# A change to a kernel

A Trainium2 kernel in raw Bass. Each change is traced through the code before it is run; then its result is given, and at the end why.

## The inputs

From the reference program:

~~~python
kernel_name = 'mk_gnn_resnorm_d2_gnn_r8_f70c3b'
~~~

The reference program's inputs, by name, type and shape:

~~~text
x: float32 [1250, 512]
src: int32 [21250]
dst: int32 [21250]
node_vec1: float32 [1250, 1]
L0_gnn_W1: float32 [512, 1024]
L0_gnn_b1: float32 [1024]
L0_gnn_W2: float32 [1024, 512]
L0_gnn_b2: float32 [512]
L0_gnn_eps: float32 [1]
L1_gnn_f_w1: float32 [64, 16]
L1_gnn_f_b1: float32 [16]
L1_gnn_f_w2: float32 [16, 16]
L1_gnn_f_b2: float32 [16]
L1_gnn_s1_w: float32 [4, 16, 512]
L1_gnn_s1_b: float32 [4, 512]
L1_gnn_b1_w: float32 [4, 16, 512]
L1_gnn_b1_b: float32 [4, 512]
L1_gnn_wq: float32 [4, 512, 512]
L1_gnn_bq: float32 [4, 512]
L1_gnn_wk: float32 [4, 512, 512]
L1_gnn_bk: float32 [4, 512]
L1_gnn_wv: float32 [4, 512, 512]
L1_gnn_bv: float32 [4, 512]
L1_gnn_wo: float32 [4, 512, 512]
L1_gnn_bo: float32 [4, 512]
L1_gnn_s2_w: float32 [4, 16, 512]
L1_gnn_s2_b: float32 [4, 512]
L1_gnn_b2_w: float32 [4, 16, 512]
L1_gnn_b2_b: float32 [4, 512]
L1_gnn_m_w1: float32 [4, 512, 512]
L1_gnn_m_b1: float32 [4, 512]
L1_gnn_m_w2: float32 [4, 512, 512]
L1_gnn_m_b2: float32 [4, 512]
~~~

## The kernel

This version passes the check below. Parts that the changes do not touch are left out, as marked.

~~~python
from contextlib import ExitStack
import numpy as np
import concourse.bass as bass
from concourse import mybir
ALU = mybir.AluOpType
ACT = mybir.ActivationFunctionType
AX = mybir.AxisListType
F32 = mybir.dt.float32
F32R = mybir.dt.float32r
BF16 = mybir.dt.bfloat16
F16 = mybir.dt.float16
I32 = mybir.dt.int32
P = 128
N = 1250
D = 512
E = 21250
H1 = 1024
L = 4
H = 4
KD = D // P
NT = -(-N // P)
NP = NT * P
ET = 125
NE = E // ET
HOT = 4
NEP = 2 * NE + 4
NOTHING = -1e30
LOWEST = -1e29
EPS = 1e-5
BANK = 512
ROUND = 12582912.0
TWO_PI = (6.28125, 0.0019353071693331003, 1.0253131677018246e-11)
GROUPS = [(0, 512), (512, 512), (1024, N - 1024)]
TILES_OF = [range(0, 4), range(4, 8), range(8, NT)]
NG = NT // 2
UNITS = [(g, h, s) for g in range(NG) for h in range(H) for s in range(2)]
def rows(t):
    return min(P, N - t * P)
ON_SCALAR = ("XT", "H", "M1", "T", "K")
ON_VECTOR = ("NB", "C1", "C2", "Y", "WO", "FS", "FB", "T", "M2", "Q", "K", "V")
STEPS = ("W", "OS", "QP", "N0", "SIN", "EXP", "AV", "S0")
MASK_PLACE = (0, 1, 2, 3, 0, 2, 3, 0, 2, 3)
HALVES = (range(0, NT // 2), range(NT // 2, NT))
def after(jobs, job, step):
    n = jobs.index(job) + 1
    return jobs[:n] + [step] + jobs[n:]
def l0_jobs():
    jobs = [("XT", t, 0) for t in range(NT)]
    jobs += [("NB", m, g) for g in range(3) for m in range(KD)]
    jobs += [("H", m, g) for g in range(3) for m in range(H1 // P)]
    for job, step in ((("H", 0, 2), "C2"), (("H", 1, 1), "C1")):
        for g in (2, 1, 0):
            jobs = after(jobs, job, (step, g, 0))
    jobs = after(jobs, ("H", 7, 0), ("SIN", 0, 0))
    jobs = after(jobs, ("H", 3, 1), ("EXP", 0, 0))
    return jobs
# ... lines 57 to 76 left out
def wo_m1_jobs():
    jobs = after(turned_and_dense("WO", "M1", "M1"), ("WO", 0, 0), ("AV", 0, 0))
    jobs = [("OS", t, 0) for t in range(2)] + jobs
    for t in range(2, NT):
        jobs.insert(jobs.index(("WO", t - 2, 0)), ("OS", t, 0))
    return after(jobs, ("M1", 1, 1), ("W", "M2", 0))
def qkv_jobs(product):
    jobs = turned_and_dense(product, "Q", "Q")
    jobs = after(jobs, ("Q", 1, 1), ("W", "K", 0))
    jobs += [("K", m, g) for g in range(3) for m in range(KD)]
    jobs = after(jobs, ("K", KD - 1, 1), ("W", "V", 0))
    jobs += [("V", t, 0) for t in range(NT)]
    jobs = after(jobs, ("V", NT - 3, 0), ("S0", 0, 0))
    for gh in range(2):
        jobs = after(jobs, ("V", 2 + gh, 0), ("QP", gh, 0))
    return jobs
def m2_last_jobs():
    return [("M2", t, 0) for t in range(NT)]
class Counts:
    def __init__(self, jobs, before=None):
        self.jobs, self.products, self.before = jobs, [], before
# ... lines 98 to 114 left out
    def eight_before(self, n):
        if n >= 8:
            return self.products[n - 8], self
        if self.before:
            return self.before.products[n - 8], self.before
        return None, self
class Now:
    def __init__(self, made, act, dve, block):
        self.made, self.act, self.dve, self.block = made, act, dve, block
def gnn_kernel(nc, x_in, src, dst, noise, W1, b1, W2, b2, eps0, f_w1, f_b1, f_w2, f_b2, s1_w, s1_b,
# ... lines 125 to 134 left out
    U = len(UNITS)
    GH = NG * H
    def now(i, eng=None):
        values = [i * per[n] + start[n] for n in range(3)]
        if eng is not None:
            values = [eng.snap(value) for value in values]
        return Now(*values, i)
    def y_stats(t):
        return 2 * t
    def n0_stats(t):
        return 2 * t + 1
    zero_now = Now(0, 0, 0, -1)
    last = now(L - 1)
    W_IN_BLOCK = {"WO": 3, "M1": 4, "M2": 5, "Q": 6, "K": 7, "V": 8}
    def w_index(kind, block):
        return 6 * block + W_IN_BLOCK[kind]
    def w_parts(kind, block):
        return (6 + KD - 1) * block + W_IN_BLOCK[kind] + 1 + (KD - 1) * (W_IN_BLOCK[kind] >= W_IN_BLOCK["WO"])
    def w_place(kind):
        return (W_IN_BLOCK[kind] + 1) % 2
    def w_loads(kind, block):
        c = W_IN_BLOCK[kind]
        return 3 * block + ((c + 1) // 2 if c % 2 else c // 2 + 1)
    x_spill = nc.dram_tensor("x_spill", (NT * P, D), F32, kind="Internal").ap()
    rec_dram = nc.dram_tensor("rec_dram", (4, 2 * P), F32, kind="Internal").ap()
    x_first = nc.dram_tensor("x_first", (NT * P, D), F32, kind="Internal").ap()
    mask_dram = nc.dram_tensor("mask_dram", (NT, P, NP), F32, kind="Internal").ap()
    with ExitStack() as ctx:
        def sb(name, shape, dt=F32):
            return ctx.enter_context(nc.sbuf_tensor(name, shape, dt))
        def sem(name):
            return ctx.enter_context(nc.semaphore(name))
# ... lines 167 to 175 left out
        small = sb("small", [P, 2, 4])
        rec = sb("rec", [P, 4, 2])
        eps1 = sb("eps1", [P, 1])
        table = sb("table", [1, NT + 1], I32)
# ... lines 180 to 182 left out
        SLAB = [("x", 20480), ("v_low", 5120), ("cond", 5024), ("q", 20480), ("kh", 40960), ("v", 20480), ("yp", 40960), ("q_parts", 4096),
                ("w", 32768), ("y", 6144), ("film", 4096), ("film_raw", 4096), ("row_bias", 6144)]
        base = -(-nc.sbuf_base // 32) * 32
        sb("slab", [P, sum(n for _, n in SLAB) // 4 + 8])
        offset = {}
        for name, size in SLAB:
            offset[name] = base
            base += size
        def at(part, plus, name, shape, dt=F32):
            return nc.alloc_sbuf_tensor_at(name, shape, dt, offset=offset[part] + plus)
# ... lines 193 to 208 left out
        s_first = at("x", 0, "s_first", [P, NP])
        rep = at("row_bias", 0, "rep", [P, 4, 2 * P])
        def s_of(u):
            n = u % 2
            return s[0:rows(n + 2 * UNITS[u][0]), n * NP:(n + 1) * NP] if u else s_first[:]
        def masked_of(u):
            n = u % 2
            return masked_s[0:rows(n + 2 * UNITS[u][0]), n, :] if u else s_first[:]
        def turn_bank(half, R):
            return ps_flat[:, (3 + 2 * half) * BANK:(3 + 2 * half) * BANK + NT // 2 * P].rearrange("p (t r) -> p t r", r=P)[:, :, 0:R]
        def sums(gh, wd):
            return ps[:, 7, gh % 2 * 2 * P:gh % 2 * 2 * P + wd]
        def turned_places(gh, half):
            first = HALVES[half][0]
            return slice(first + half * (gh % 2) * (NT // 2), first + half * (gh % 2) * (NT // 2) + NT // 2)
        y = at("y", 0, "y", [P, 3, D])
        film = at("film", 0, "film", [96, 2 * D], F32R)
        film_raw = at("film_raw", 0, "film_raw_t", [96, 2 * D])
        row_bias = at("row_bias", 0, "row_bias_t", [P, 3, D])
        relu_out = at("v", 0, "relu_out", [P, 2, D])
        counts = at("kh", 0, "counts", [P, NT, NP])
        phase = at("yp", 20480, "phase", [64, 2, N])
        xT = at("q", 0, "xT", [P, KD, N])
        x_high = at("w", 0, "x_high", [P, NT, D], F32R)
        x_low = at("x", 0, "x_low", [P, NT, D], F32R)
        mask_out = at("yp", 20480, "mask_out", [P, 2, NP])
        mask_log = at("yp", 30720, "mask_log", [P, 2, NP])
        hidden = at("kh", 0, "hidden", [P, H1 // P, N])
        w1_l0 = at("w", 20480, "w1_l0", [P, KD, H1])
        w2_l0 = at("w", 0, "w2_l0", [P, H1 // P, D])
        x1 = at("v", 0, "x1", [P, NT, D])
        iota_n = at("yp", 0, "iota_n", [P, NP], F16)
        hot = at("yp", 2560, "hot", [P, HOT, NP + P], BF16)
        idx_rows = at("yp", 14848, "idx_rows", [P, 4, ET], I32)
        idx_f = at("yp", 16896, "idx_f", [P, 4, ET])
        span = at("yp", 18944, "span", [P, 4, NT])
        tl = at("yp", 19200, "tl", [NT, 2, NE])
        tl_iota = at("yp", 20608, "tl_iota", [NT, NE])
        tl_i32 = at("yp", 21504, "tl_i32", [NT, NE], I32)
        parts = at("yp", 24896, "parts", [1, 3, NT])
        most = at("yp", 25024, "most", [1, 1])
        spans = at("yp", 24832, "spans", [P, 4])
        bounds = at("yp", 24576, "bounds", [NT, 4])
        edge_of = at("yp", 24640, "edge_of", [NT, 2])
        edge_of_i = at("yp", 24672, "edge_of_i", [NT, 2], I32)
        earlier = at("yp", 24704, "earlier", [NT, NT])
        rel = at("v", 0, "rel", [NT, 3, NE])
        emb = at("v", 0, "emb", [64, KD, N])
        edge = at("film", 0, "edge", [ET, 2, NEP])
        minus_dst = at("v", 10240, "minus_dst", [ET, NEP])
        dst_gap = at("v", 12288, "dst_gap", [ET, 2, P])
        f_mats = at("q_parts", 0, "f_mats", [64, 32])
        ps = ctx.enter_context(nc.psum_tensor("ps", [P, 8, BANK], F32))
        ps_flat = ps[:].rearrange("p b c -> p (b c)")
        idx_in, x_in_s, small_in, noise_in = sem("idx_in"), sem("x_loaded"), sem("small_in"), sem("noise_in")
        w1_in, w2_in, b2_in = sem("w1_in"), sem("w2_in"), sem("b2_in")
        consts = sem("consts")
        idx_t, tiles_s = sem("idx_transposed"), sem("edge_tables")
        bounds_ready, bounds_turned = sem("bounds_ready"), sem("bounds_turned")
        dv = sem("dve_step")
        hot_ready, hot_used = sem("hot_ready"), sem("hot_used")
        gap_ready, dst_hot_ready, minus_dst_ready = sem("dst_gap_ready"), sem("dst_hot_ready"), sem("minus_dst_ready")
        counts_out = sem("counts_out")
        cond_dve, cond_act = sem("cond_dve"), sem("cond_act")
        made = sem("product_made")
        act_out, dve_out = sem("copied_by_scalar"), sem("copied_by_vector")
        stat_s, mv_ready, rstd_ready, ve_s, biased = (
            sem("stats_made"), sem("mean_var_ready"), sem("rstd_ready"), sem("ve"), sem("bias_added"))
        x_high_done, x_split, x_whole = sem("x_high"), sem("x_split"), sem("x_whole_again")
        l0_twice, l0_ready = sem("x_twice"), sem("l0_normed")
        mask_ln, mask_dve, mask_ready, mask_saved = sem("mask_ln"), sem("mask_dve"), sem("mask_ready"), [sem(f"mask_saved_{n}") for n in range(2)]
        mask_in = [sem(f"mask_in_{n}") for n in range(4)]
        padded, tails_clear = sem("padding_cleared"), sem("tails_clear")
        w_in = [sem("w_in_first"), sem("w_in_second")]
        w_high, w_ready = sem("w_high"), sem("w_ready")
        bqk_in, mb1_in, film_in = sem("bq_bk_in"), sem("m_b1_in"), sem("film_in")
        bv_in, bo_in, mb2_in = sem("bv_in"), sem("bo_in"), sem("m_b2_in")
        film_hi, film_ready = sem("film_high"), sem("film_ready")
        q_high, q_ready = sem("q_high"), sem("q_ready")
        o_high, o_ready = sem("o_high"), sem("o_ready")
        h_high, h_ready = sem("h_high"), sem("h_ready")
        scored, masked, negm_s, exp_done = sem("scored"), sem("masked"), sem("neg_max"), sem("exp_done")
        den_s, rec_ready, rec_saved, rep_in, scaled = sem("denominator"), sem("reciprocal"), sem("reciprocal_saved"), sem("reciprocal_spread"), sem("head_scaled")
        v_high, v_ready = sem("v_high"), sem("v_ready")
        x_spilled, x_back = sem("x_spilled"), [sem(f"x_back_{t}") for t in range(NT)]
        turned, p_high, p_ready, summed, head_out = sem("turned"), sem("weights_high"), sem("weights_ready"), sem("summed"), sem("head_out")
        x1_saved, x1_in, x1_late, added, y_out, out_s = sem("x1_saved"), sem("x1_in"), sem("x1_late"), sem("x1_added"), sem("y_out"), sem("out_written")
        passed = sem("passed_waits")
        block = ctx.enter_context(nc.Block())
        EXACT = 4096
        CONSTS = 12
        QUADS_AT, BEFORE_AT = 2 ** 8, 2 ** 14
        TILES_DONE = 13
        def all_edge_tiles(engine):
            found = []
            for j in range(0, NT, 4):
                n = min(4, NT - j)
                _, packed = nc.values_load_multi_w_load_instructions(table[0:1, j:j + n], engines=(engine,), min_val=0,
                                                                     max_val=2 ** 24 - 1)
                found += packed
            return found
        def edge_tiles(eng, packed):
            first = eng.snap(packed & (QUADS_AT - 1)).with_bounds(min_val=0, max_val=NE - 1)
            quads = eng.snap((packed >> 8) & (BEFORE_AT // QUADS_AT - 1)).with_bounds(min_val=1, max_val=NE // HOT + 1)
            before = eng.snap(packed >> 14).with_bounds(min_val=0, max_val=NT * (NE // HOT + 1))
            return first, quads, before
        @block.sync
        def _(sp):
            for a, ind in enumerate((src, dst)):
                r = ind.rearrange("(t e) -> t e", e=ET)
                sp.dma_start(idx_rows[:, 2 * a, :], r[0:P]).then_inc(idx_in, 16)
                sp.dma_start(idx_rows[0:NE - P, 2 * a + 1, :], r[P:NE]).then_inc(idx_in, 16)
            sp.dma_start(x[:, 0:NT - 1, :], x_in[0:(NT - 1) * P].rearrange("(t p) d -> p t d", p=P)).then_inc(x_in_s, 16)
            sp.dma_start(x[0:rows(NT - 1), NT - 1, :], x_in[(NT - 1) * P:N]).then_inc(x_in_s, 16)
            sp.dma_start(f_mats[0:64, 0:16], f_w1[:, :]).then_inc(small_in, 16)
            sp.dma_start(f_mats[0:16, 16:32], f_w2[:, :]).then_inc(small_in, 16)
            sp.dma_start(f_bias[:, 0:1], f_b1.rearrange("(p o) -> p o", o=1)).then_inc(small_in, 16)
            sp.dma_start(f_bias[:, 1:2], f_b2.rearrange("(p o) -> p o", o=1)).then_inc(small_in, 16)
            sp.dma_start(eps1[:], eps0.rearrange("(o n) -> o n", o=1).broadcast_to([P, 1])).then_inc(small_in, 16)
            sp.dma_start(l0_bias[:], b1.rearrange("(m p) -> p m", p=P), allow_slow_non_contiguous=True).then_inc(small_in, 16)
            sp.dma_start(w1_l0[:], W1.rearrange("(k p) n -> p k n", p=P)).then_inc(w1_in, 16)
            sp.dma_start(row_bias[:, 2, :], b2.rearrange("(o n) -> o n", o=1).broadcast_to([P, D])).then_inc(b2_in, 16)
            def load_col(n, b, i, s_):
                sp.dma_start(col_bias[:, n, :], b[i].rearrange("(m p) -> p m", p=P),
                             allow_slow_non_contiguous=True).then_inc(s_, 16)
            def load_row(n, b, i, s_):
                sp.dma_start(row_bias[:, n, :], b[bass.ds(i, 1)].broadcast_to([P, D])).then_inc(s_, 16)
            def load_film(i, sw, sb_, bw, bb):
                for c, (wt, bt) in enumerate(((sw, sb_), (bw, bb))):
                    for r in range(3):
                        sp.dma_start(film_raw[32 * r:32 * r + 16, c * D:(c + 1) * D], wt[i]).then_inc(film_in, 16)
                        sp.dma_start(film_raw[32 * r + 16:32 * r + 17, c * D:(c + 1) * D], bt[bass.ds(i, 1)]).then_inc(film_in, 16)
            def load_w(kind, wt, i):
                p = w_place(kind)
                sp.dma_start(w_raw[:, p, 1, :, :], wt[i].rearrange("(k p) n -> p k n", p=P)).then_inc(w_in[p], 16)
            load_col(0, bq, 0, bqk_in)
            load_col(1, bk, 0, bqk_in)
            load_col(2, m_b1, 0, mb1_in)
            load_row(0, bv, 0, bv_in)
            load_row(1, bo, 0, bo_in)
            for t in range(NT):
                sp.wait_ge(mask_ready, t + 1)
                sp.dma_start(mask_dram[t], mask_out[:, t % 2, :]).then_inc(mask_saved[t % 2], 16)
            for n in range(2):
                sp.wait_ge(mask_saved[n], 16 * NT // 2)
            sp.dma_start(phase[0:32, 0, :], noise.rearrange("n o -> o n").broadcast_to([32, N])).then_inc(noise_in, 16)
            sp.wait_ge(padded, 2)
            load_film(0, s1_w, s1_b, b1_w, b1_b)
            sp.wait_ge(x_whole, NT)
            sp.dma_start(w2_l0[:], W2.rearrange("(k p) n -> p k n", p=P)).then_inc(w2_in, 16)
            sp.wait_ge(made, l0.end[0])
            load_w("Q", wq, 0)
            sp.wait_ge(l0_twice, 2 * NT)
            load_row(2, m_b2, 0, mb2_in)
            for t in range(NT):
                sp.wait_ge(l0_ready, t + 1)
                sp.dma_start(x_first[t * P:t * P + rows(t)], x[0:rows(t), t, :]).then_inc(x1_saved, 16)
            load_w("K", wk, 0)
            def load_mask(t):
                sp.dma_start(masks[MASK_PLACE[t]][:], mask_dram[t]).then_inc(mask_in[MASK_PLACE[t]], 16)
            def spill_x(i):
                for t in range(NT):
                    sp.wait_ge(biased, i * 2 * NT + t + 1)
                    sp.dma_start(x_spill[t * P:t * P + rows(t)], x[0:rows(t), t, :]).then_inc(x_spilled, 16)
            def reload_x(t):
                sp.dma_start(x[0:rows(t), t, :], x_spill[t * P:t * P + rows(t)]).then_inc(x_back[t], 16)
            def attention_loads(jl, c, i):
                sp.wait_ge(made, c.made + jl.made["Q", KD - 1, 2])
                load_w("V", wv, i)
                load_mask(0)
                sp.wait_ge(made, c.made + jl.made["K", KD - 1, 2])
                load_w("WO", wo, i)
                load_mask(1)
            spill_x(0)
            attention_loads(qkv0, zero_now, 0)
            def spread_reciprocals(gh, i):
                sizes = [rows(2 * (gh // H) + k) for k in range(2)]
                sp.wait_ge(rec_ready, i * U + 2 * gh + 2)
                for k, R in enumerate(sizes):
                    sp.dma_start(rec_dram[gh % 4, k * P:k * P + R].rearrange("(p o) -> p o", o=1),
                                 rec[0:R, gh % 4, k:k + 1]).then_inc(rec_saved, 16)
                sp.wait_ge(rec_saved, (i * GH + gh + 1) * 32)
                wd = sum(sizes)
                sp.dma_start(rep[:, gh % 4, 0:wd], rec_dram[gh % 4:gh % 4 + 1, 0:wd].broadcast_to([P, wd])).then_inc(rep_in, 16)
            def block_loads(c, more):
                i = c.block
                sp.wait_ge(film_ready, 2 * i + 1)
                load_film(i, s2_w, s2_b, b2_w, b2_b)
                sp.wait_ge(made, c.made)
                for t in range(2, 4):
                    load_mask(t)
                for gh in range(GH):
                    spread_reciprocals(gh, i)
                    if gh == 0:
                        reload_x(0)
                        reload_x(1)
                    for t in range(4, NT):
                        old = max(n for n in range(t) if MASK_PLACE[n] == MASK_PLACE[t])
                        last_use = UNITS.index((old // 2, H - 1, old % 2))
                        if last_use // 2 == gh:
                            sp.wait_ge(masked, i * U + last_use + 1)
                            load_mask(t)
                sp.wait_ge(turned, i * U + U)
                load_w("M1", m_w1, i)
                sp.wait_ge(head_out, i * GH + GH)
                for t in range(2, NT):
                    reload_x(t)
                if more:
                    sp.wait_ge(scaled, i * GH + GH)
                    sp.wait_ge(biased, i * 2 * NT + NT)
                    load_row(0, bv, i + 1, bv_in)
                    load_row(1, bo, i + 1, bo_in)
                    load_col(0, bq, i + 1, bqk_in)
                    load_col(1, bk, i + 1, bqk_in)
                    sp.wait_ge(film_ready, 2 * i + 2)
                    load_film(i + 1, s1_w, s1_b, b1_w, b1_b)
                sp.wait_ge(made, c.made + wo_m1.made["WO", NT - 1, 0])
                load_w("M2", m_w2, i)
                if more:
                    sp.wait_ge(made, c.made + wo_m1.made["M1", KD - 1, 2])
                    load_w("Q", wq, i + 1)
                    sp.wait_ge(biased, i * 2 * NT + 2 * NT)
                    sp.wait_ge(h_ready, (i + 1) * 3 * KD)
                    load_row(2, m_b2, i + 1, mb2_in)
                    load_col(2, m_b1, i + 1, mb1_in)
                    sp.wait_ge(made, c.made + m2_qkv.made["M2", NT - 1, 0])
                    load_w("K", wk, i + 1)
                    spill_x(i + 1)
                    attention_loads(m2_qkv, c, i + 1)
            with sp.Fori(0, L - 1) as i:
                block_loads(now(i, sp), True)
            block_loads(last, False)
            sp.wait_ge(x1_saved, 16 * NT)
            for t in (*range(2, NT), 0, 1):
                if t == 2:
                    sp.wait_ge(summed, L * GH)
                elif t == 0:
                    sp.wait_ge(h_ready, L * 3 * KD)
                sp.dma_start(x1[0:rows(t), t, :], x_first[t * P:t * P + rows(t)]).then_inc(x1_in if t >= 2 else x1_late, 16)
            for t in range(NT):
                sp.wait_ge(y_out, t + 1)
                sp.dma_start(out[t * P:t * P + rows(t)], x[0:rows(t), t, :]).then_inc(out_s, 16)
            sp.wait_ge(out_s, 16 * NT)
        @block.gpsimd
        def _(pool):
            nc.gpsimd.memset(ident[:], 0.0).then_inc(consts, 1)
            nc.gpsimd.memset(half[:], -0.5).then_inc(consts, 1)
            nc.gpsimd.memset(edge[:, 0, :], -1.0).then_inc(consts, 1)
            nc.gpsimd.memset(edge[:, 1, :], -1.0).then_inc(consts, 1)
            pool.wait_ge(consts, 4)
            nc.gpsimd.affine_select(out=ident_r[:], in_=ident[:], compare_op=ALU.not_equal, fill=1.0, base=0,
                                    pattern=[[-1, P]], channel_multiplier=1).then_inc(consts, 1)
            nc.gpsimd.iota(iota_n[:], [[1, NP]], base=0, channel_multiplier=0,
                           allow_small_or_imprecise_dtypes=True).then_inc(consts, 1)
            nc.gpsimd.iota(tl_i32[:], [[1, NE]], base=0, channel_multiplier=0).then_inc(consts, 1)
            nc.gpsimd.iota(edge_of_i[:], [[P, 2]], base=0, channel_multiplier=P).then_inc(consts, 1)
            nc.gpsimd.memset(earlier[:], 1.0).then_inc(consts, 1)
            pool.wait_ge(consts, CONSTS - 3)
            nc.gpsimd.affine_select(out=earlier[:], in_=earlier[:], compare_op=ALU.is_gt, fill=0.0, base=0,
                                    pattern=[[1, NT]], channel_multiplier=-1).then_inc(consts, 1)
            nc.gpsimd.memset(minus_one[:], -1.0).then_inc(consts, 1)
            nc.gpsimd.iota(freq[:, 0:1].bitcast(I32), [[0, 1]], base=1, channel_multiplier=1).then_inc(consts, 1)
            def rstd_of(t, n):
                R = rows(t)
                pool.wait_ge(mv_ready, n + 1)
                pool.sem_inc(passed)
                nc.gpsimd.tensor_scalar(ve[0:R, t:t + 1], mv[0:R, t, 1:2], EPS, None, ALU.add).then_inc(ve_s, 1)
                pool.wait_ge(ve_s, n + 1)
                nc.gpsimd.tensor_tensor(rstd[0:R, t:t + 1], ve[0:R, t:t + 1], half[0:R, :], ALU.pow).then_inc(rstd_ready, 1)
            def split_film(n):
                pool.wait_ge(film_in, (n + 1) * 12 * 16)
                pool.sem_inc(passed)
                nc.gpsimd.tensor_copy(film[:], film_raw[:]).then_inc(film_hi, 1)
                pool.wait_ge(film_hi, n + 1)
                nc.gpsimd.tensor_tensor(film[64:96, :], film_raw[64:96, :], film[64:96, :].bitcast(F32),
                                        ALU.subtract).then_inc(film_ready, 1)
                pool.wait_ge(film_ready, n + 1)
            nc.gpsimd.memset(film_raw[:], 0.0).then_inc(padded, 1)
            pool.wait_ge(padded, 1)
            nc.gpsimd.affine_select(out=film_raw[0:32, 0:D], in_=film_raw[0:32, 0:D], compare_op=ALU.not_equal, fill=1.0,
                                    base=-17, pattern=[[0, D]], channel_multiplier=1).then_inc(padded, 1)
            pool.wait_ge(made, l0.made["NB", KD - 1, 2])
            pool.wait_ge(x_in_s, 32)
            pool.wait_ge(b2_in, 16)
            for t in range(NT):
                xt = x[0:rows(t), t, :]
                nc.gpsimd.tensor_tensor(xt, x_low[0:rows(t), t, :].bitcast(F32), x_high[0:rows(t), t, :].bitcast(F32),
                                        ALU.add).then_inc(x_whole, 1)
            for t in range(NT):
                xt = x[0:rows(t), t, :]
                if t == 0:
                    pool.wait_ge(x_whole, NT)
                nc.gpsimd.tensor_tensor(xt, xt, xt, ALU.add).then_inc(l0_twice, 1)
                pool.wait_ge(l0_twice, 2 * t + 1)
                nc.gpsimd.tensor_tensor(xt, xt, row_bias[0:rows(t), 2, :], ALU.add).then_inc(l0_twice, 1)
            split_film(0)
            for t in range(NT):
                rstd_of(t, y_stats(t))
                rstd_of(t, n0_stats(t))
            def add_bias(t, jl, c, row):
                R = rows(t)
                pool.wait_ge(dve_out, c.dve + jl.dve_out["FS", t, 0])
                nc.gpsimd.tensor_tensor(x[0:R, t, :], x[0:R, t, :], row_bias[0:R, row, :], ALU.add).then_inc(biased, 1)
            pool.wait_ge(x1_saved, 16 * NT)
            pool.wait_ge(bo_in, 16)
            for t in range(NT):
                add_bias(t, qkv0, zero_now, 1)
            def q_part(gh, i):
                g, h = gh // H, gh % H
                wd = rows(2 * g) + rows(2 * g + 1)
                pool.wait_ge(q_high, i * GH + gh + 1)
                nc.gpsimd.tensor_tensor(q_parts[:, gh % 2, 1, 0:wd], q[:, h, g * 2 * P:g * 2 * P + wd],
                                        q_parts[:, gh % 2, 0, 0:wd].bitcast(F32), ALU.subtract).then_inc(q_ready, 1)
            def reciprocals(gh, i):
                g = gh // H
                for k in range(2):
                    R = rows(2 * g + k)
                    pool.wait_ge(exp_done, i * U + 2 * gh + k + 1)
                    pool.sem_inc(passed)
                    nc.gpsimd.tensor_scalar(small[0:R, k, 3:4], small[0:R, k, 2:3], 0.5, None, ALU.max).then_inc(den_s, 1)
                    pool.wait_ge(den_s, i * U + 2 * gh + k + 1)
                    nc.gpsimd.tensor_tensor(rec[0:R, gh % 4, k:k + 1], small[0:R, k, 3:4], minus_one[0:R, :],
                                            ALU.pow).then_inc(rec_ready, 1)
            def scale_head_output(gh, i):
                g, h = gh // H, gh % H
                wd = rows(2 * g) + rows(2 * g + 1)
                pool.wait_ge(head_out, i * GH + gh + 1)
                pool.wait_ge(rep_in, (i * GH + gh + 1) * 16)
                outputs = q[:, h, g * 2 * P:g * 2 * P + wd]
                nc.gpsimd.tensor_tensor(outputs, outputs, rep[:, gh % 4, 0:wd], ALU.mult).then_inc(scaled, 1)
            def pool_attention(i):
                for gh in range(GH):
                    reciprocals(gh, i)
                    if gh + 2 < GH:
                        q_part(gh + 2, i)
                    if gh >= 3:
                        scale_head_output(gh - 3, i)
                scale_head_output(GH - 3, i)
            def split_head_outputs(t, i):
                tile = slice(t * P, t * P + rows(t))
                pool.wait_ge(o_high, i * NT + t + 1)
                nc.gpsimd.tensor_tensor(kh[:, 1, :, tile], q[:, :, tile], kh[:, 0, :, tile].bitcast(F32),
                                        ALU.subtract).then_inc(o_ready, 1)
            def pool_block(c, more):
                i = c.block
                pool.wait_ge(made, c.made)
                split_film(2 * i + 1)
                pool_attention(i)
                pool.wait_ge(mb2_in, i * 16 + 16)
                split_head_outputs(0, i)
                split_head_outputs(1, i)
                for t in range(NT + 1):
                    if t == 1:
                        scale_head_output(GH - 2, i)
                        scale_head_output(GH - 1, i)
                    if t + 2 < NT:
                        split_head_outputs(t + 2, i)
                    if t < NT:
                        rstd_of(t, (2 * i + 2) * NT + t)
                    if t >= 1:
                        add_bias(t - 1, wo_m1, c, 2)
                if more:
                    pool.wait_ge(made, c.made + wo_m1.made["FB", NT - 1, 0])
                    split_film(2 * i + 2)
                    pool.wait_ge(bo_in, i * 16 + 32)
                    for t in range(NT + 1):
                        if t < NT:
                            rstd_of(t, (2 * i + 3) * NT + t)
                        if t >= 1:
                            add_bias(t - 1, m2_qkv, c, 1)
                    for gh in range(2):
                        q_part(gh, i + 1)
            for gh in range(2):
                q_part(gh, 0)
            with pool.Fori(0, L - 1) as i:
                pool_block(now(i, pool), True)
            pool_block(last, False)
            for t in (*range(2, NT), 0, 1):
                R = rows(t)
                if t == 2:
                    pool.wait_ge(x1_in, 16 * (NT - 2))
                elif t == 0:
                    pool.wait_ge(x1_late, 32)
                pool.wait_ge(biased, 2 * L * NT)
                nc.gpsimd.tensor_tensor(x[0:R, t, :], x[0:R, t, :], x1[0:R, t, :], ALU.add).then_inc(added, 1)
            for t in range(NT):
                rstd_of(t, (2 * L + 1) * NT + t)
        @block.scalar
        def _(act):
            for t in range(NT):
                R = rows(t)
                act.wait_ge(made, l0.made["XT", t, 0])
                nc.scalar.copy(xT[:, :, t * P:t * P + R],
                               ps[:, l0.bank["XT", t, 0], :].rearrange("p (k r) -> p k r", r=P)[:, :, 0:R]).then_inc(act_out, 1)
            act.wait_ge(x_in_s, 32)
            for R, t0, t1 in ((P, 0, NT - 1), (rows(NT - 1), NT - 1, NT)):
                nc.scalar.copy(x_high[0:R, t0:t1, :], x[0:R, t0:t1, :]).then_inc(x_high_done, 1)
            act.wait_ge(tiles_s, TILES_DONE)
            act.wait_ge(minus_dst_ready, 1)
            def dst_hots(j, t, quad):
                for m in range(2):
                    nc.scalar.activation(dst_gap[:, m, :], iota_n[0:ET, j * P:(j + 1) * P], ACT.Abs,
                                         bias=minus_dst[:, bass.ds(t + HOT - 2 + m, 1)]).then_inc(gap_ready, 1)
                act.wait_ge(hot_used, quad * HOT + HOT)
                act.wait_ge(gap_ready, quad * 2 + 2)
                nc.scalar.activation(hot[0:ET, HOT - 2:HOT, NP:NP + P], dst_gap[:], ACT.Relu, bias=1.0,
                                     scale=-1.0).then_inc(dst_hot_ready, 1)
                act.wait_ge(dst_hot_ready, quad + 1)
                act.sem_inc(passed)
            column = act.alloc_register("column")
            def counts_copy(j, tiles_before):
                act.reg_mov(column, j * P)
                at_column = act.snap(column).with_bounds(min_val=0, max_val=NP - P)
                act.wait_ge(hot_used, tiles_before * HOT + HOT)
                nc.scalar.copy(counts[:, :, bass.ds(at_column, P)],
                               ps_flat[:, BANK * 3 * (j % 2):BANK * 3 * (j % 2) + NP].rearrange("p (i d) -> p i d", d=P)
                               ).then_inc(counts_out, 1)
            for j, packed in enumerate(all_edge_tiles(mybir.EngineType.Activation)):
                first, quads, before = edge_tiles(act, packed)
                dst_hots(j, first, before)
                if j:
# ... lines 630 to 655 left out
            def q_part(gh, i, queries_out=None):
                g, h = gh // H, gh % H
                wd = rows(2 * g) + rows(2 * g + 1)
                if gh < 2:
                    act.wait_ge(dve_out, queries_out)
                else:
                    act.wait_ge(scored, i * U + 2 * gh - 2)
                nc.scalar.copy(q_parts[:, gh % 2, 0, 0:wd], q[:, h, g * 2 * P:g * 2 * P + wd]).then_inc(q_high, 1)
            def split_head_outputs(t, i):
                R = rows(t)
                act.wait_ge(scaled, i * GH + (t // 2 + 1) * H)
                nc.scalar.copy(kh[:, 0, :, t * P:t * P + R], q[:, :, t * P:t * P + R]).then_inc(o_high, 1)
            def exp(u, i):
                g, h, k = UNITS[u]
                R = rows(2 * g + k)
                act.wait_ge(negm_s, i * U + u + 1)
                if u >= 2:
                    act.wait_ge(rec_ready, i * U + u - 1)
                act.sem_inc(passed)
                to = s_first[:] if u == 0 else s[0:R, bass.ds(p_place + (u % 2) * NP, NP)]
                nc.scalar.activation(to, masked_of(u), ACT.Exp, bias=small[0:R, u % 2, 1:2],
                                     accum_out=small[0:R, u % 2, 2:3]).then_inc(exp_done, 1)
            def products(jl, c, norm):
                for kind, a, b in jl.jobs:
# ... lines 680 to 694 left out
                    elif kind in ON_SCALAR:
                        act.wait_ge(made, c.made + jl.made[kind, a, b])
                        bank = ps[:, jl.bank[kind, a, b], :]
                        if kind == "T":
                            R = rows(a)
# ... lines 700 to 718 left out
            def attention(c):
                i = c.block
                for u, (g, h, k) in enumerate(UNITS):
                    gh = u // 2
                    if k == 1 and gh + 2 < GH:
                        q_part(gh + 2, i)
                    R = rows(2 * g + k)
# ... lines 726 to 747 left out
        def _(dve):
            step = [0]
            def chain(ins):
                step[0] += 1
                ins.then_inc(dv, 1)
                dve.wait_ge(dv, step[0])
# ... lines 754 to 759 left out
            for a, R in ((0, P), (1, NE - P)):
                chain(nc.vector.tensor_reduce(spans[0:R, 2 * a:2 * a + 1], idx_f[0:R, 2 + a, :], AX.X, ALU.min))
                chain(nc.vector.tensor_reduce(spans[0:R, 2 * a + 1:2 * a + 2], idx_f[0:R, 2 + a, :], AX.X, ALU.max))
                for n in (2 * a, 2 * a + 1):
                    nc.vector.tensor_copy(span[0:R, n, :], spans[0:R, n:n + 1].broadcast_to([R, NT])).then_inc(tiles_s, 1)
            dve.wait_ge(idx_t, 1)
            nc.vector.tensor_copy(edge[:, 0, 0:NE], ps[0:ET, 0, 0:NE]).then_inc(tiles_s, 1)
# ... lines 767 to 799 left out
            def hots(j, t, n):
                for m in range(HOT):
                    dve.wait_ge(hot_used, n + m + 1)
                    src_hot = nc.vector.tensor_scalar(hot[0:ET, m, 0:NP], iota_n[0:ET],
                                                      edge[:, 0, bass.ds(t + m, 1)], None, ALU.is_equal)
                    if m < HOT - 2:
                        nc.vector.tensor_scalar(hot[0:ET, m, NP:NP + P], iota_n[0:ET, j * P:(j + 1) * P],
                                                edge[:, 1, bass.ds(t + m, 1)], None, ALU.is_equal).then_inc(hot_ready, 1)
                    else:
                        src_hot.then_inc(hot_ready, 1)
            for j, packed in enumerate(all_edge_tiles(mybir.EngineType.DVE)):
                first, quads, before = edge_tiles(dve, packed)
                with dve.Fori(0, quads) as k:
# ... lines 813 to 815 left out
            for t in range(NT):
                R = rows(t)
                nc.vector.tensor_tensor(x_low[0:R, t, :], x[0:R, t, :], x_high[0:R, t, :].bitcast(F32),
                                        ALU.subtract).then_inc(x_split, 1)
            def stats_begin(t):
                nc.vector.bn_stats(stat6[0:rows(t), t, :], x[0:rows(t), t, :]).then_inc(stat_s, 1)
            def stats_end(t, n):
                R = rows(t)
                dve.wait_ge(stat_s, n + 1)
                dve.sem_inc(passed)
                nc.vector.bn_aggr(mv[0:R, t, :], stat6[0:R, t, :]).then_inc(mv_ready, 1)
            def stats(t, n):
                stats_begin(t)
                stats_end(t, n)
            def mask_tile(t):
                if t == 0:
                    dve.wait_ge(counts_out, NT + 2)
                if t >= 2:
                    dve.wait_ge(mask_saved[t % 2], 16 * (t // 2))
                nc.vector.tensor_scalar(mask_log[:, t % 2, :], counts[:, t, :], 1.0, None, ALU.max).then_inc(mask_dve, 1)
                nc.vector.tensor_scalar(mask_out[:, t % 2, :], counts[:, t, :], 0.5, NOTHING, ALU.is_lt,
                                        ALU.mult).then_inc(mask_dve, 1)
                dve.wait_ge(mask_dve, 2 * t + 2)
                dve.wait_ge(mask_ln, t + 1)
                nc.vector.tensor_tensor(mask_out[:, t % 2, :], mask_out[:, t % 2, :], mask_log[:, t % 2, :],
                                        ALU.add).then_inc(mask_ready, 1)
# ... lines 842 to 857 left out
            def silu():
                dve.wait_ge(dve_out, l0.dve_out["C1", 2, 0])
                dve.sem_inc(cond_dve, 1)
                dve.wait_ge(cond_act, 3)
                chain(nc.vector.tensor_scalar(emb[0:16, 1, :], emb[0:16, 1, :], 1.0, None, ALU.add))
                chain(nc.vector.reciprocal(emb[0:16, 1, :], emb[0:16, 1, :]))
                nc.vector.tensor_tensor(emb[0:16, 2, :], emb[0:16, 0, :], emb[0:16, 1, :], ALU.mult).then_inc(cond_dve, 1)
                chain(nc.vector.memset(emb[0:32, 3, :], 1.0))
            def condition_parts():
                dve.wait_ge(dve_out, l0.dve_out["C2", 2, 0])
                nc.vector.tensor_copy(cond[0:32, :], emb[0:32, 3, :]).then_inc(cond_dve, 1)
                dve.wait_ge(cond_dve, 5)
                nc.vector.tensor_copy(cond[64:96, :], emb[0:32, 3, :]).then_inc(cond_dve, 1)
                nc.vector.tensor_tensor(cond[32:64, :], emb[0:32, 3, :], cond[0:32, :].bitcast(F32),
                                        ALU.subtract).then_inc(cond_dve, 1)
                dve.wait_ge(cond_dve, 7)
# ... lines 874 to 900 left out
            def v_low_part(t, i):
                dve.wait_ge(v_high, i * NT + t + 1)
                R = rows(t)
                nc.vector.tensor_tensor(v_low[0:R, t, :], v_sum[0:R, t, :], v[0:R, t, :].bitcast(F32),
                                        ALU.subtract).then_inc(v_ready, 1)
            def weights_low(u, i):
                gh, k = u // 2, u % 2
                R = rows(2 * (gh // H) + k)
                for half in range(2):
                    places = turned_places(gh, half)
                    dve.wait_ge(p_high, (i * U + u) * 2 + half + 1)
                    nc.vector.tensor_tensor(pT[:, 1, places, k * P:k * P + R], turn_bank(half, R),
                                            pT[:, 0, places, k * P:k * P + R].bitcast(F32), ALU.subtract).then_inc(p_ready, 1)
            def mask(u, i):
                g, h, k = UNITS[u]
                t = 2 * g + k
                R = rows(t)
# ... lines 918 to 930 left out
            def head_output(gh, i):
                g, h = gh // H, gh % H
                wd = rows(2 * g) + rows(2 * g + 1)
                dve.wait_ge(summed, i * GH + gh + 1)
                nc.vector.tensor_copy(q[:, h, g * 2 * P:g * 2 * P + wd], sums(gh, wd)).then_inc(head_out, 1)
            def products(jl, c, norm):
                before = (norm + 1) * NT
                for kind, a, b in jl.jobs:
                    R = rows(a) if kind in ("Y", "N0", "T", "V", "WO", "M2") else P
# ... lines 940 to 946 left out
                    if kind == "AV":
                        head_output(GH - 1, c.block)
                        continue
                    if kind == "S0":
# ... lines 951 to 1027 left out
            def last_norm(t):
                R = rows(t)
                dve.wait_ge(rstd_ready, (2 * L + 1) * NT + t + 1)
                nc.vector.tensor_scalar(x[0:R, t, :], x[0:R, t, :], mv[0:R, t, 0:1], rstd[0:R, t:t + 1],
                                        ALU.subtract, ALU.mult).then_inc(y_out, 1)
            def norm_tile(jl, c, n, a, n_next):
                R = rows(a)
# ... lines 1035 to 1049 left out
            def attention(c):
                i = c.block
                for u, (g, h, k) in enumerate(UNITS):
                    R = rows(2 * g + k)
# ... lines 1054 to 1076 left out
        def _(pe):
            mm = nc.tensor.matmul
            def bank_of(jl, key, c):
                old, its = jl.eight_before(jl.products.index(key))
                if old in its.dve_out:
                    pe.wait_ge(dve_out, c.dve + its.dve_out[old])
                elif old is not None:
                    pe.wait_ge(act_out, c.act + its.act_out[old])
                return ps[:, jl.bank[key], :]
# ... lines 1086 to 1097 left out
            def turn_x(t):
                R = rows(t)
                bank = bank_of(l0, ("XT", t, 0), zero_now)
                for k in range(KD):
                    mine = nc.tensor.transpose(bank[:, k * P:k * P + R], x[0:R, t, k * P:(k + 1) * P], ident[0:R, 0:R])
                mine.then_inc(made, 1)
            for t in range(4):
                turn_x(t)
            pe.wait_ge(bounds_ready, 1)
            for a, (value, onto) in enumerate(((0, ident), (1, ident), (1, earlier))):
                mine = mm(ps[0:1, 7, a * NT:(a + 1) * NT], bounds[:, value:value + 1], onto[0:NT, 0:NT], start=True, stop=True)
            mine.then_inc(bounds_turned, 1)
# ... lines 1110 to 1117 left out
                def quad(q, first):
                    n = q * HOT
                    for m in range(HOT):
                        pe.wait_ge(hot_ready, n + m + 1)
                        if m == HOT - 2:
                            pe.wait_ge(dst_hot_ready, q + 1)
                        for i in range(NT):
                            c0 = place * 3 * BANK + i * P
                            mine = mm(ps_flat[:, c0:c0 + P], hot[0:ET, m, i * P:(i + 1) * P], hot[0:ET, m, NP:NP + P],
                                      start=first and m == 0 and i % 4 == 0, stop=True, skip_group_check=True)
                        mine.then_inc(hot_used, 1)
# ... lines 1129 to 1131 left out
            pe.sem_inc(counts_out, 2)
            for j, packed in enumerate(all_edge_tiles(mybir.EngineType.PE)):
                _, quads, before = edge_tiles(pe, packed)
                count_block(j, j % 2, quads, before)
            pe.wait_ge(counts_out, NT + 2)
            pe.wait_ge(x_high_done, 2)
            def neighbour_sums(left, right):
                for kind, a, b in l0.jobs:
                    if kind == "NB":
                        c0, cn = GROUPS[b]
                        bank = bank_of(l0, (kind, a, b), zero_now)
                        for n in range(2):
                            for k in range(NT):
                                R = rows(k)
# ... lines 1146 to 1178 left out
            PARTS = ((1, 0), (0, 1), (0, 0))
            def three_passes(to, left, right, first=True, final=True):
                for n, (a, b) in enumerate(PARTS):
                    mine = mm(to, left(a), right(b), start=first and n == 0, stop=final and n == 2)
                return mine
            def scores(u, i):
                g, h, k = UNITS[u]
                R = rows(2 * g + k)
                gh = u // 2
                if k == 0:
                    pe.wait_ge(q_ready, i * GH + gh + 1)
                if u >= 1:
                    pe.wait_ge(masked, i * U + u)
                for b, (c0, cn) in enumerate(((0, 512), (512, 512), (1024, 256))):
                    mine = three_passes(ps[0:R, b, 0:cn], lambda n: q_parts[:, gh % 2, n, k * P:k * P + R],
                                        lambda n: kh[:, n, h, c0:c0 + cn])
                mine.then_inc(scored, 1)
            def weigh(gh, part, i):
                g, h = gh // H, gh % H
                wd = rows(2 * g) + rows(2 * g + 1)
                weights = (i * U + 2 * gh + 1) * 2 + part + 1
                pe.wait_ge(p_high, weights)
                if part == 0:
                    if gh == 0:
                        pe.wait_ge(v_ready, i * NT + NT)
                    if gh >= 1:
                        pe.wait_ge(head_out, i * GH + gh)
                place = turned_places(gh, part).start - HALVES[part][0]
                for n, (a, b) in enumerate(((1, 0), (0, 0), (0, 1))):
                    if b == 1:
                        pe.wait_ge(p_ready, weights)
                    for t in HALVES[part]:
                        left = (v, v_low)[a][:, t, h * P:(h + 1) * P]
                        mine = mm(sums(gh, wd), left, pT[:, b, place + t, 0:wd], start=(n == 0 and t == 0),
                                  stop=(n == 2 and t == NT - 1))
                if part == 1:
                    mine.then_inc(summed, 1)
            def products(jl, c, norm):
                for kind, a, b in jl.jobs:
                    if kind == "AV":
                        for part in range(2):
                            weigh(GH - 1, part, c.block)
                    if kind == "S0":
                        pe.wait_ge(dve_out, c.dve + jl.dve_out["V", NT - 4, 0])
# ... lines 1223 to 1226 left out
                    if kind == "WO" and a == 2:
                        pe.wait_ge(head_out, c.block * GH + GH)
                    bank = bank_of(jl, (kind, a, b), c)
                    if kind in ("FS", "FB"):
                        R = rows(a)
# ... lines 1232 to 1237 left out
                    elif kind == "Y":
                        R = rows(a)
# ... lines 1240 to 1245 left out
                    elif kind == "T":
                        R = rows(a)
# ... lines 1248 to 1261 left out
                    else:
                        R = rows(a)
# ... lines 1264 to 1275 left out
            def attention(c):
                i = c.block
                pe.wait_ge(dve_out, c.dve)
                for u, (g, h, k) in enumerate(UNITS):
                    R = rows(2 * g + k)
# ... lines 1281 to 1284 left out
                    pe.wait_ge(exp_done, i * U + u + 1)
                    for half, tiles in enumerate(HALVES):
                        turn = turn_bank(half, R)
                        if u >= 1:
# ... lines 1289 to 1305 left out
_INS = ['x', 'src', 'dst', 'node_vec1', 'L0_gnn_W1', 'L0_gnn_b1', 'L0_gnn_W2', 'L0_gnn_b2', 'L0_gnn_eps',
# ... lines 1307 to 1310 left out
def kernel(**inputs):
# ... lines 1312 to 1317 left out
    for name in _INS:
        a = _np.ascontiguousarray(inputs[name])
        arrays[f"in_{name}_dram"] = a
        args.append(nc.dram_tensor(f"in_{name}_dram", a.shape, _mybir.dt.from_np(a.dtype), kind="ExternalInput").ap())
    args.append(nc.dram_tensor("out_dram", (N, D), F32, kind="ExternalOutput").ap())
# ... lines 1323 to 1326 left out
~~~

## The check

Each version is built for the chip and then run in the instruction-level simulator with its race detector on. The run must end, and the outputs must be finite and agree with the reference within bounds. A version can fail by a data race, a semaphore race, a deadlock, NaN or inf, wrong values, a read of memory that it has not written, or a refusal by the build. The simulator fills memory that was never written with NaN and refuses most reads of bytes that still belong to an earlier tile.

## Change 1, to the kernel above

~~~diff
--- before.py
+++ after.py
@@ -288,7 +288,9 @@
         o_high, o_ready = sem("o_high"), sem("o_ready")
         h_high, h_ready = sem("h_high"), sem("h_ready")
         scored, masked, negm_s, exp_done = sem("scored"), sem("masked"), sem("neg_max"), sem("exp_done")
-        den_s, rec_ready, rec_saved, rep_in, scaled = sem("denominator"), sem("reciprocal"), sem("reciprocal_saved"), sem("reciprocal_spread"), sem("head_scaled")
+        den_s, rec_ready, scaled = sem("denominator"), sem("reciprocal"), sem("head_scaled")
+        rec_saved = [sem(f"reciprocal_saved_{n}") for n in range(2)]
+        rep_in = [sem(f"reciprocal_spread_{n}") for n in range(4)]
         v_high, v_ready = sem("v_high"), sem("v_ready")
         x_spilled, x_back = sem("x_spilled"), [sem(f"x_back_{t}") for t in range(NT)]
         turned, p_high, p_ready, summed, head_out = sem("turned"), sem("weights_high"), sem("weights_ready"), sem("summed"), sem("head_out")
@@ -381,15 +383,16 @@
                 load_mask(1)
             spill_x(0)
             attention_loads(qkv0, zero_now, 0)
+            def save_reciprocals(gh, i):
+                sp.wait_ge(rec_ready, i * U + 2 * gh + 2)
+                for k in range(2):
+                    R = rows(2 * (gh // H) + k)
+                    sp.dma_start(rec_dram[gh % 4, k * P:k * P + R].rearrange("(p o) -> p o", o=1),
+                                 rec[0:R, gh % 4, k:k + 1]).then_inc(rec_saved[gh % 2], 16)
             def spread_reciprocals(gh, i):
-                sizes = [rows(2 * (gh // H) + k) for k in range(2)]
-                sp.wait_ge(rec_ready, i * U + 2 * gh + 2)
-                for k, R in enumerate(sizes):
-                    sp.dma_start(rec_dram[gh % 4, k * P:k * P + R].rearrange("(p o) -> p o", o=1),
-                                 rec[0:R, gh % 4, k:k + 1]).then_inc(rec_saved, 16)
-                sp.wait_ge(rec_saved, (i * GH + gh + 1) * 32)
-                wd = sum(sizes)
-                sp.dma_start(rep[:, gh % 4, 0:wd], rec_dram[gh % 4:gh % 4 + 1, 0:wd].broadcast_to([P, wd])).then_inc(rep_in, 16)
+                wd = rows(2 * (gh // H)) + rows(2 * (gh // H) + 1)
+                sp.wait_ge(rec_saved[gh % 2], (i * (GH // 2) + gh // 2 + 1) * 32)
+                sp.dma_start(rep[:, gh % 4, 0:wd], rec_dram[gh % 4:gh % 4 + 1, 0:wd].broadcast_to([P, wd])).then_inc(rep_in[gh % 4], 16)
             def block_loads(c, more):
                 i = c.block
                 sp.wait_ge(film_ready, 2 * i + 1)
@@ -398,7 +401,9 @@
                 for t in range(2, 4):
                     load_mask(t)
                 for gh in range(GH):
-                    spread_reciprocals(gh, i)
+                    save_reciprocals(gh, i)
+                    if gh >= 1:
+                        spread_reciprocals(gh - 1, i)
                     if gh == 0:
                         reload_x(0)
                         reload_x(1)
@@ -413,6 +418,8 @@
                 sp.wait_ge(head_out, i * GH + GH)
                 for t in range(2, NT):
                     reload_x(t)
+                    if t == 5:
+                        spread_reciprocals(GH - 1, i)
                 if more:
                     sp.wait_ge(scaled, i * GH + GH)
                     sp.wait_ge(biased, i * 2 * NT + NT)
@@ -533,7 +540,7 @@
                 g, h = gh // H, gh % H
                 wd = rows(2 * g) + rows(2 * g + 1)
                 pool.wait_ge(head_out, i * GH + gh + 1)
-                pool.wait_ge(rep_in, (i * GH + gh + 1) * 16)
+                pool.wait_ge(rep_in[gh % 4], (i * (GH // 4) + gh // 4 + 1) * 16)
                 outputs = q[:, h, g * 2 * P:g * 2 * P + wd]
                 nc.gpsimd.tensor_tensor(outputs, outputs, rep[:, gh % 4, 0:wd], ALU.mult).then_inc(scaled, 1)
             def pool_attention(i):
@@ -558,7 +565,7 @@
                 split_head_outputs(0, i)
                 split_head_outputs(1, i)
                 for t in range(NT + 1):
-                    if t == 1:
+                    if t == 5:
                         scale_head_output(GH - 2, i)
                         scale_head_output(GH - 1, i)
                     if t + 2 < NT:
~~~

### Trace

1. The diff, hunk by hunk. Constants: NT = 10, NG = 5, H = 4, GH = 20, U = 40, L = 4.
- Hunk 1: `rec_saved` becomes 2 semaphores and `rep_in` becomes 4, four more in total.
- Hunk 2: `spread_reciprocals` is split. `save_reciprocals` copies `rec` to `rec_dram[gh % 4]` on `rec_saved[gh % 2]`. The spread copies `rec_dram` to `rep[:, gh % 4]` on `rep_in[gh % 4]`.
- Hunk 3: the SP loop issues save(gh), then spread(gh-1).
- Hunk 4: spread(19) moves to after `reload_x(5)`, behind `sp.wait_ge(turned, ...)` and `sp.wait_ge(head_out, i * GH + GH)`.
- Hunk 5: the pool waits on `rep_in[gh % 4]` with a new count.
- Hunk 6: the pool's `scale_head_output(18)` and `(19)` move from t == 1 to t == 5.

2. Counts on `rec_saved`. Each save adds 32, with 10 saves per parity per block. The wait is `(i*10 + gh//2 + 1)*32`.
- i=0: gh=0 waits 32 on [0], gh=1 waits 32 on [1], gh=2 waits 64, gh=19 waits 320.
- i=1, gh=0 waits 352.
- Can a later save fill the count? The SP order is save(gh), save(gh+1), wait and spread(gh), save(gh+2). The next increment on the same parity is issued after the wait has passed.
- save(0) of the next block follows spread(18) and spread(19). Only one pair of DMAs can meet each wait.

3. Counts on `rep_in`. There are 5 spreads per slot per block and the wait is `(i*5 + gh//4 + 1)*16`: gh=0 waits 16, gh=4 waits 32, gh=19 waits 80, and i=1, gh=3 waits 96. The Trainium skill, "DMA: Bandwidth & Descriptors", warns that two DMAs in flight on one semaphore can fill each other's count.
- Can spread(gh+4) be in flight with spread(gh)? It follows save(gh+5), which needs `rec_ready` from `reciprocals(gh+5)`.
- The pool runs scale(gh) in iteration gh+3, earlier in its stream. Its `rep_in` wait has passed before that increment exists.
- spread(19) and spread(15) share slot 3. scale(15) is in iteration 18, and save(19) needs reciprocals(19). This is ordered.
- spread(18) against scale(14), in iteration 17, is covered the same way.

4. Overwrite of `rep[gh % 4]` against the read by scale(gh-4). That read is in pool iteration gh-1. The spread now follows reciprocals(gh+1), one iteration later than before. Between them the pool passes `pool.wait_ge(den_s, ...)` on later pool instructions, so the distance only grows.

5. Overwrite of `rec_dram[gh % 4]` by save(gh) against the read by spread(gh-4). save(gh) needs reciprocals(gh). That comes after scale(gh-4) in iteration gh-1, whose `rep_in` wait means the spread has landed. For gh = 0..3 of the next block, scale(16..19) all precede `pool_attention(i+1)`. No overlap remains.

6. Overwrite of `rec[gh % 4]` by reciprocals(gh+4) against save(gh). scale(gh) in iteration gh+3 waited for spread(gh), which waited for `rec_saved`. The chain closes it.

7. Deadlock inside the attention loop? scale(gh-3) in iteration gh needs spread(gh-3), which is issued after save(gh-2) and needs reciprocals(gh-2), already done. scale(17) after the loop needs spread(17), issued at gh=18. The mask waits stay at the end of their SP iteration, and spread(gh-1) precedes them. spread(gh) now sits behind the `masked` wait for unit 2gh or 2gh+1, which exp and `rec_ready` of gh already imply. No cycle appears here.

8. Pool order after hunk 6: split(0), split(1), then
- t=0: split(2), rstd(0)
- t=1: split(3), rstd(1), bias(0)
- t=2: split(4), rstd(2), bias(1)
- t=3: split(5), rstd(3), bias(2)
- t=4: split(6), rstd(4), bias(3)
- t=5: scale(18), scale(19), split(7), rstd(5)
- t=6: split(8), rstd(6), bias(5)

Pool split(t) waits `o_high >= i*10+t+1`. The scalar side waits `scaled >= i*20 + (t//2+1)*4`: tiles 0 and 1 need 4, tiles 6 and 7 need 16, tiles 8 and 9 need 20. Before t=5 `scaled` stands at 18, enough for tile 7.

9. Does the scalar engine block on OS(8) before something the pool needs ahead of t=5? `wo_m1_jobs` inserts ("OS", t) just before ("WO", t-2), so OS(8) stands before WO(6). The pool before t=5 needs rstd(4), from the stats after WO(4), and bias(3), from FS(3).
- These need the FS jobs of tiles up to 3 and WO up to 4.
- A cycle would require a scalar job feeding FS(3) or WO(4) to be listed after WO(6)'s slot.
- The passing code bounds this in part. There, pool split(7) at t=5 precedes bias(4), and split(8) at t=6 follows bias(4) and rstd(5), with WO(8) depending on it.
- rstd(5) after scale is no new constraint.
- The lag of FS, FB and T behind WO is set in `turned_and_dense` and `products`, which are left out.
- FS is in ON_VECTOR, and PE products do not wait on OS(8) until WO(8). One link through the scalar engine is `bank_of` reuse waiting on `act_out` of T or M1 eight products back. The printed lines show no cycle.

10. Does spread(19) wait on anything behind scale(19)? SP needs `turned >= i*U+U` and `head_out >= i*20+20`. The second comes from AV, placed after WO(0). Reloads 2..5 carry no waits, and `rec_saved[1]` is fed by save(19). The old scale(19) already needed `head_out` 20. SP's `wait_ge(scaled, i*GH+GH)` comes after the spread. It is reachable.

11. `rep` aliases `row_bias` bytes 0..4095, that is rows 0 and 1. The loads of `bv` and `bo` follow `sp.wait_ge(scaled, i*GH+GH)`. That needs scale(19), which needs spread(19) landed. The pool's `add_bias(..., 2)` at t=1..4 reads row 2, bytes 4096..6143, outside `rep`. The first spread of a block now comes later than before.

12. `q` is written in place by the late scales, heads 2 and 3, columns 1024..1249. Splits 0..7 on both engines touch columns below 1024. Splits 8 and 9 read `q` only after `scaled >= 20`. Later writers of `q` in `products` are left out. A Q output of the next block comes after WO(8) and WO(9), which follow the scales.

13. Build. No operand, shape or engine is new; widths 256 and 128+98=226 are unchanged. The kernel's semaphores number about 90, plus 4, against the 256 on the core (the Trainium skill, "Trainium Kernel Development and Optimization"), of which some are reserved.

14. Weighing. The counts agree, and each new wait has one set of increments that can meet it. The riskiest new access is spread(19) writing `rep[:, 3]` near the `bo` reload into the same bytes, closed by `sp.wait_ge(scaled, i * GH + GH)`. The remaining doubt is a deadlock through OS(8) in the left-out job order. The forecast is a pass.

Verdict before the run: it passes the check (chance of passing: 77 in 100).

### Result

The version passed the check.

## Why change 1 passed

A near version failed with a semaphore race:

~~~text
SemaphoreRace: SP (I-275) waits for semaphore $169 reciprocal_saved >= 32, which can be met by SP (I-259) (incremented it to 16), SP (I-260) (incremented it to 32) and also by SP (I-266) (incremented it to 48), SP (I-267) (incremented it to 64): on hardware the wait may pass after either.
~~~

From that version to this one:

~~~diff
--- before.py
+++ after.py
@@ -289,5 +289,7 @@
         h_high, h_ready = sem("h_high"), sem("h_ready")
         scored, masked, negm_s, exp_done = sem("scored"), sem("masked"), sem("neg_max"), sem("exp_done")
-        den_s, rec_ready, rec_saved, rep_in, scaled = sem("denominator"), sem("reciprocal"), sem("reciprocal_saved"), sem("reciprocal_spread"), sem("head_scaled")
+        den_s, rec_ready, scaled = sem("denominator"), sem("reciprocal"), sem("head_scaled")
+        rec_saved = [sem(f"reciprocal_saved_{n}") for n in range(2)]
+        rep_in = [sem(f"reciprocal_spread_{n}") for n in range(4)]
         v_high, v_ready = sem("v_high"), sem("v_ready")
         x_spilled, x_back = sem("x_spilled"), [sem(f"x_back_{t}") for t in range(NT)]
@@ -387,9 +389,9 @@
                     R = rows(2 * (gh // H) + k)
                     sp.dma_start(rec_dram[gh % 4, k * P:k * P + R].rearrange("(p o) -> p o", o=1),
-                                 rec[0:R, gh % 4, k:k + 1]).then_inc(rec_saved, 16)
+                                 rec[0:R, gh % 4, k:k + 1]).then_inc(rec_saved[gh % 2], 16)
             def spread_reciprocals(gh, i):
                 wd = rows(2 * (gh // H)) + rows(2 * (gh // H) + 1)
-                sp.wait_ge(rec_saved, (i * GH + gh + 1) * 32)
-                sp.dma_start(rep[:, gh % 4, 0:wd], rec_dram[gh % 4:gh % 4 + 1, 0:wd].broadcast_to([P, wd])).then_inc(rep_in, 16)
+                sp.wait_ge(rec_saved[gh % 2], (i * (GH // 2) + gh // 2 + 1) * 32)
+                sp.dma_start(rep[:, gh % 4, 0:wd], rec_dram[gh % 4:gh % 4 + 1, 0:wd].broadcast_to([P, wd])).then_inc(rep_in[gh % 4], 16)
             def block_loads(c, more):
                 i = c.block
@@ -539,5 +541,5 @@
                 wd = rows(2 * g) + rows(2 * g + 1)
                 pool.wait_ge(head_out, i * GH + gh + 1)
-                pool.wait_ge(rep_in, (i * GH + gh + 1) * 16)
+                pool.wait_ge(rep_in[gh % 4], (i * (GH // 4) + gh // 4 + 1) * 16)
                 outputs = q[:, h, g * 2 * P:g * 2 * P + wd]
                 nc.gpsimd.tensor_tensor(outputs, outputs, rep[:, gh % 4, 0:wd], ALU.mult).then_inc(scaled, 1)
~~~

The fragile place is the new SP order. `save_reciprocals(gh, i)` is issued before `spread_reciprocals(gh - 1, i)`, so two pairs of saves can be in flight when the spread waits. The message implies the rule: an increment that a wait does not count must be ordered after the wait or after the increments that the wait counts. The Trainium skill, "DMA: Bandwidth & Descriptors", agrees: DMAs in flight on one semaphore can fill each other's count, so each in-flight slot needs its own.

The near version kept one `rec_saved`. I-259 and I-260 are likely save(0), and I-266 and I-267 likely save(1). I-275 is likely `sp.wait_ge(rec_saved, (i * GH + gh + 1) * 32)` for gh = 0. Save(1) can supply part or all of the 32, and the spread could then read `rec_dram[0]` before save(0) has landed.

`rec_saved[gh % 2]` prevents this. Save(1) counts on the other semaphore, and save(2) is issued only after `sp.wait_ge(rec_saved[gh % 2], (i * (GH // 2) + gh // 2 + 1) * 32)` has passed for gh = 0. The original kernel was safe with one semaphore because its wait stood between each pair of saves and the next pair.

Whether the split of `rep_in` was also needed: not run. The pass settles nothing about the chip.

The trace in hindsight. Step 2 decided it: no later save on the same parity is issued before the wait passes. Step 14 ranked the `rep`/`bo` alias as riskiest; the near version broke at `rec_saved`.

False steps:
- Step 13, "about 90": the printed `sem` calls give 97, and 101 after the change.
- Step 4, "follows reciprocals(gh+1)": this holds for gh = 0..18. Spread(19) follows reciprocals(19) and the `turned` and `head_out` waits.
- Step 8, the list at t=5: it leaves out bias(4), which runs there after rstd(5).
- Step 9, "`act_out` of T": T is also in `ON_VECTOR`, and `bank_of` tests `its.dve_out` first, so for T the wait is likely on `dve_out`; the lines of `Counts` that decide it are left out.

Steps 9 and 12 rested on the left-out `turned_and_dense` and the partly left-out `products`, and step 7's `masked` remark on the partly left-out `mask`. The pass settles, for the simulator, the deadlock doubt through OS(8) and the doubt over later writers of `q`.

To carry over. When a change pipelines DMAs so that the next transfer is issued before the wait on the previous one, list for each wait every DMA that can be in flight on its semaphore. Check that a slot's next increment is ordered after that slot's wait, or after the increments that the wait counts.
